# A change to a kernel

A Trainium2 kernel in raw Bass. Each change is traced through the code before it is run; then its result is given, and at the end why.

## The inputs

From the reference program:

~~~python
kernel_name = 'mk_xattn_ffn_d2_seqx_r8_37a8e2'
~~~

The reference program's inputs, by name, type and shape:

~~~text
x: float32 [16, 56, 256]
ctx_1024: float32 [16, 1500, 128]
L0_xattn_Wq: float32 [256, 256]
L0_xattn_bq: float32 [256]
L0_xattn_Wk: float32 [128, 256]
L0_xattn_bk: float32 [256]
L0_xattn_Wv: float32 [128, 256]
L0_xattn_bv: float32 [256]
L0_xattn_Wkv_dca: float32 [128, 512]
L0_xattn_bkv_dca: float32 [512]
L0_xattn_qn_w: float32 [16]
L0_xattn_qn_b: float32 [16]
L0_xattn_kn_w: float32 [16]
L0_xattn_kn_b: float32 [16]
L0_xattn_kn_dca_w: float32 [16]
L0_xattn_kn_dca_b: float32 [16]
L0_xattn_Wo: float32 [256, 256]
L0_xattn_bo: float32 [256]
L0_ffn_input_ids: int32 [4, 128]
L0_ffn_gate_w: float32 [16, 256]
L0_ffn_gate_b: float32 [16]
L0_ffn_W1: float32 [16, 176, 256]
L0_ffn_W3: float32 [16, 176, 256]
L0_ffn_W2: float32 [16, 256, 176]
L0_ffn_Ws1: float32 [176, 256]
L0_ffn_Ws3: float32 [176, 256]
L0_ffn_Ws2: float32 [256, 176]
L1_xattn_Wq: float32 [256, 2048]
L1_xattn_Wk: float32 [128, 2048]
L1_xattn_Wv: float32 [128, 2048]
L1_xattn_Wo: float32 [2048, 256]
L1_xattn_gq: float32 [128]
L1_xattn_gk: float32 [128]
L1_ffn_w_gate: float32 [832, 256]
L1_ffn_w_up: float32 [832, 256]
L1_ffn_w_down: float32 [256, 832]
~~~

## The kernel

This version passes the check below. Parts that the changes do not touch are left out, as marked.

~~~python
from contextlib import ExitStack
import numpy as np
import concourse.bass as bass
from concourse import mybir
F32 = mybir.dt.float32
BF16 = mybir.dt.bfloat16
F32R = mybir.dt.float32r
U32 = mybir.dt.uint32
ALU = mybir.AluOpType
ACT = mybir.ActivationFunctionType
X = mybir.AxisListType.X
P = 128
B, NQ, D = 16, 56, 256
# ... lines 14 to 17 left out
NK = 12
# ... lines 19 to 30 left out
RING = 4
# ... lines 32 to 36 left out
def first_splits(nc, g, ctx):
    sb = lambda n, s, d=F32: ctx.enter_context(nc.sbuf_tensor(f"n_{n}", s, d))
    N = lambda n: g.sem(f"n_{n}")
# ... lines 40 to 68 left out
def centre_queries(dve, g):
# ... lines 70 to 74 left out
    for n, (t, lo, hi) in enumerate(parts):
        dve.wait_ge(g.wqa_steps, 1 + n)
        dve.scalar_tensor_tensor(out=by_head(t), in0=g.qmean[:, lo:hi].unsqueeze(2).broadcast_to([P, hi - lo, HD0]),
# ... lines 78 to 87 left out
def split_first_weights(dve, g):
# ... lines 89 to 92 left out
    for n, (t, m) in enumerate(((g.kbias, g.bmean), (g.wkv, g.wmean))):
        dve.wait_ge(g.w0_steps, 1 + n)
        dve.scalar_tensor_tensor(out=by_head(t[:, 0:D]), in0=m[:, :, None].broadcast_to([P, H, HD0]),
# ... lines 96 to 104 left out
def phase_keys(nc, g):
    with ExitStack() as ctx:
        sb = lambda n, s, d=F32: ctx.enter_context(nc.sbuf_tensor(f"n_{n}", s, d))
        N = lambda n: g.sem(f"n_{n}")
# ... lines 109 to 123 left out
        scaled, rooted, inverted = N("scaled"), N("rooted"), N("inverted")
# ... lines 125 to 175 left out
        def _(pool):
            def high_y(b, i, pair):
# ... lines 178 to 181 left out
                pool.tensor_tensor(yh[i][:, :], yT[i][:, :], g.ones[:, 0:1].broadcast_to([P, SEQ]), ALU.mult)\
# ... lines 183 to 190 left out
            def step(b, i, pair):
                for j in range(NK):
# ... lines 193 to 204 left out
                    if held(c):
# ... lines 206 to 209 left out
                        pool.tensor_tensor(by_head(khat[0:n, k % KH, :])[:, :, 0:HD0 - 1],
                                           by_head(kb[0:n, k % KB, :])[:, :, 0:HD0 - 1],
                                           rs[0:n, k, :].unsqueeze(2).broadcast_to([n, H, HD0 - 1]), ALU.mult)\
# ... lines 213 to 220 left out
        def _(pe):
            pe.wait_ge(w_split, 2)
            def step(b, i, pair):
                if held(b):
                    pe.wait_ge(y_split, b + 1)
                def squared_heads(j, s):
                    n, unit = rows1(j), 2 * (NK * b + j) + s
                    high, low = yh[i][:, j * P:j * P + n], yl[i][:, j * P:j * P + n]
                    if later(unit - 2):
                        pe.wait_ge(slot_free, unit - 2)
# ... lines 231 to 260 left out
        def _(act):
            def roots(b):
                act.wait_ge(scaled, b + 1)
                act.activation(g.rk[:, b, :, :], g.rk[:, b, :, :], ACT.Sqrt).then_inc(rooted, 1)
            def step(b, i, pair):
                for j in range(NK):
                    def squares(s):
                        n, unit = rows1(j), 2 * (NK * b + j) + s
                        act.wait_ge(prod, unit + 1)
                        if later(unit - 2):
                            act.wait_ge(sq_free, unit - 2)
# ... lines 272 to 304 left out
        def _(dve):
            dve.memset(eps0[:, :], 1e-6).then_inc(set_up, 1)
            dve.memset(g.rk[:, :, NK - 1, :], 1.0).then_inc(set_up, 1)
            dve.memset(v1[1][:, :, :, :], 1.0).then_inc(set_up, 1)
            dve.wait_ge(set_up, 6)
            def scale(b):
                dve.wait_ge(sq_free, 2 * NK * (b + 1))
                dve.tensor_scalar(g.rk[:, b, :, :], g.rk[:, b, :, :], 1.0 / HD1, 1e-5, ALU.mult, ALU.add)\
                    .then_inc(scaled, 1)
            def invert(b, j):
                dve.reciprocal(g.rk[:, b, j:j + 3, :], g.rk[:, b, j:j + 3, :]).then_inc(inverted, 1)
            def step(b, i, pair):
                for j in range(NK):
                    def sums(s):
                        n, unit = rows1(j), 2 * (NK * b + j) + s
                        dve.wait_ge(slot_free, unit + 1)
                        dve.tensor_reduce(g.rk[0:n, b, j, 8 * s:8 * s + 8],
# ... lines 322 to 402 left out
def phase_queries0(nc, g):
# ... lines 404 to 406 left out
    with ExitStack() as ctx:
        sb = lambda n, s, d=F32: ctx.enter_context(nc.sbuf_tensor(f"q0_{n}", s, d))
        S = lambda n: g.sem(f"q0_{n}")
# ... lines 410 to 415 left out
        normed, scaled, d_ready, d_psum, high, split = [
            S(n) for n in ("normed", "scaled", "d_ready", "d_psum", "high", "split")]
# ... lines 418 to 489 left out
        def _(dve):
# ... lines 491 to 502 left out
            def biased(s):
                dve.wait_ge(q_psum, s + 1)
                dve.tensor_tensor(of(z, s), ps[s][0:TT, :].rearrange("p (a n) -> p a n", a=GT),
                                  g.qrow[0:TT, 0:1, :].broadcast_to([TT, GT, D]), ALU.add).then_inc(z_ready, 1)
# ... lines 507 to 509 left out
            def normalise(s):
# ... lines 511 to 513 left out
                dve.tensor_tensor(by_head(of(z, s)), by_head(of(z, s)),
                                  ss[:, s, :].unsqueeze(2).broadcast_to([TT, GT * H, HD0]), ALU.mult).then_inc(normed, 1)
                dve.wait_ge(normed, s + 1)
                dve.tensor_tensor(of(zs, s), of(z, s), prod[0:TT, :, :].broadcast_to([TT, GT, D]), ALU.mult).then_inc(scaled, 1)
                dve.wait_ge(scaled, s + 1)
                heads = by_head(of(zs, s))
                dve.tensor_tensor(by_head(of(zd, s)), heads, heads[:, :, HD0 - 1:HD0].broadcast_to([TT, GT * H, HD0]),
# ... lines 521 to 542 left out
def phase_dca(nc, g):
    NKD = B * DCA
    GB = 4
    with ExitStack() as ctx:
        sb = lambda n, s, d=F32: ctx.enter_context(nc.sbuf_tensor(f"d_{n}", s, d))
        S = lambda n: g.sem(f"d_{n}")
# ... lines 549 to 565 left out
        v_psum, v_ready, s_psum, s_max, s_ready, p_ready, p_sum, p_inv, pn_ready = [
            S(n) for n in ("v_psum", "v_ready", "s_psum", "s_max", "s_ready", "p_ready", "p_sum", "p_inv", "pn_ready")]
# ... lines 568 to 578 left out
        def _(pe):
# ... lines 580 to 601 left out
            def scores(n):
                if n >= 2:
                    pe.wait_ge(s_ready, n - 1)
# ... lines 605 to 638 left out
        def _(act):
# ... lines 640 to 642 left out
            def exponentials(n):
                act.wait_ge(s_ready, n + 1)
# ... lines 645 to 658 left out
        def _(pool):
            pool.memset(eps[:, :], 1e-6).then_inc(eps_set, 1)
            pool.wait_ge(y_in, 16)
            pool.tensor_copy(yrep[:, :, :, :], ydT[:, :].rearrange("p (b k) -> p b k", b=B).unsqueeze(2)
                             .broadcast_to([P, B, 8, DCA])).then_inc(rep_ready, 1)
        @block.vector
        def _(dve):
            kh = kk[:, :, :].rearrange("p t (h d) -> p (t h) d", d=HD0)
            sh = ksq[:, :, :].rearrange("p t (h d) -> p (t h) d", d=HD0)
            wide = lambda col: col.unsqueeze(2).broadcast_to([P, 2 * H, HD0])
# ... lines 669 to 682 left out
            def masked_values(n):
                dve.wait_ge(v_psum, n + 1)
                dve.tensor_tensor(vm[:, 2 * n:2 * n + 2, :].rearrange("p b (a c) -> p (b a) c", a=2),
                                  pv[:, :].rearrange("p (a c) -> p a c", a=4),
                                  g.blk[:, :].unsqueeze(1).broadcast_to([P, 4, P]), ALU.mult).then_inc(v_ready, 1)
# ... lines 688 to 693 left out
            for half in range(2):
                dve.tensor_tensor(km[:, half, :, :, :],
                                  kT[:, half, :].rearrange("p (b k) -> p b k", b=B).unsqueeze(2).broadcast_to([P, B, 8, DCA]),
                                  g.hmask[:, :].unsqueeze(1).unsqueeze(3).broadcast_to([P, B, 8, DCA]), ALU.mult)\
                   .then_inc(km_ready, 1)
            p3 = lambda n: pr[n % 2][:, :, :, :].rearrange("p b h k -> p (b h) k")
            along = lambda col: col.unsqueeze(2).broadcast_to([NQ, GB * H, DCA])
            def shift(n):
# ... lines 702 to 707 left out
                dve.tensor_tensor(p3(n), s3, along(smax[n % 2][:, :]), ALU.subtract).then_inc(s_ready, 1)
# ... lines 709 to 730 left out
def split_wq(pool, g, c):
    w, high, low = g.wq[c % 2][:, :, :], g.wqh[c % 2][:, :, :], g.wql[c % 2][:, :, :]
    pool.wait_ge(g.wq_in[c % 2], 16 * (c // 2) + 16)
    pool.tensor_tensor(high, w, g.ones[:, 0:1].unsqueeze(1).broadcast_to([P, 2, HC * HD1]), ALU.mult).then_inc(g.wq_high, 1)
    pool.wait_ge(g.wq_high, c + 1)
    pool.tensor_tensor(low, w, high, ALU.subtract).then_inc(g.wq_split, 1)
def phase_queries1(nc, g):
# ... lines 738 to 741 left out
    with ExitStack() as ctx:
        sb = lambda n, s, d=F32: ctx.enter_context(nc.sbuf_tensor(f"q1_{n}", s, d))
        S = lambda n: g.sem(f"q1_{n}")
# ... lines 745 to 800 left out
        def _(pool):
# ... lines 802 to 805 left out
            def key_weights_of(c):
# ... lines 807 to 809 left out
                pool.tensor_tensor(wkh[c % 2][:, :, :], wk[c % 2][:, :, :], g.ones[:, 0:1].unsqueeze(1).broadcast_to([P, HC, C]),
# ... lines 811 to 833 left out
        def _(pe):
# ... lines 835 to 857 left out
            def back(v, c, h, half):
# ... lines 859 to 868 left out
            for u in range(UNITS + BACK):
# ... lines 870 to 873 left out
                if piece(u):
                    back(*piece(u))
# ... lines 876 to 917 left out
        def _(dve):
# ... lines 919 to 927 left out
            def normalise(u):
# ... lines 929 to 933 left out
                dve.tensor_tensor(by_head(qn[u % 4]), by_head(pq[u % 4][0:TT, :]),
                                  ss[:, u % 4, :].unsqueeze(2).broadcast_to([TT, HC, HD1]), ALU.mult).then_inc(q_normed, 1)
# ... lines 936 to 941 left out
            def scale_keys(c):
                if c == 0:
                    dve.wait_ge(sc_in, 32)
                    dve.tensor_scalar(scale[:, 2:3], scale[:, 0:1], scale[:, 1:2], HD1 ** -0.5,
                                      ALU.mult, ALU.mult).then_inc(sc_ready, 1)
                    dve.wait_ge(sc_ready, 2)
                dve.wait_ge(wk_in[c % 2], 16 * (c // 2) + 16)
                dve.tensor_scalar(wk[c % 2][:, :, :], wk[c % 2][:, :, :], scale[:, 2:3], None, ALU.mult).then_inc(wk_scaled, 1)
            def first_low(n):
                dve.wait_ge(q0_high, n + 1)
                cols = slice(2 * NQ * n, 2 * NQ * (n + 1))
                dve.tensor_tensor(g.Ql[:, cols], qo[place[n]][:, 0, :], g.Qh[:, cols], ALU.subtract).then_inc(q0_split, 1)
            def low_outputs(n):
                dve.wait_ge(copied, 8 * n + 8)
                dve.tensor_tensor(qo[place[n]][:, batches(1), :].bitcast(F32R), qo[place[n]][:, batches(1), :],
                                  qe[place[n]][:, batches(1), :], ALU.subtract).then_inc(dve_lowered, 1)
            for u in range(UNITS + BACK):
                if 0 <= u - 1 < UNITS:
                    normalise(u - 1)
                if 0 <= u - HL < UNITS:
                    low(u - HL)
                if u < UNITS:
                    sums(u)
                if u < UNITS and u % NT == 3:
                    scale_keys(u // NT)
                if piece(u) and piece(u)[0] % 4 == 2:
                    first_low(piece(u)[0] // 4)
                if piece(u) and piece(u)[0] % 4 == 3 and piece(u)[0] // 4 >= SHARED:
                    low_outputs(piece(u)[0] // 4)
def first_context(nc, g, ctx):
    sb = lambda n, s, d=F32: ctx.enter_context(nc.sbuf_tensor(f"a1_{n}", s, d))
    g.yh, g.yl = [[sb(f"{n}0", [P, SEQ], F32R)] for n in ("yh", "yl")]
    g.y1 = [sb(f"y1{i}", [P, NK, C + 1]) for i in range(2)]
    g.Qh, g.Ql = [sb(f"{n}0", [P, HQ], F32R) for n in ("Qh", "Ql")]
    g.ys_in, g.y1_in = [[g.sem(f"a1_{n}_in{i}") for i in range(2)] for n in ("ys", "y1")]
    g.q_stored = [g.sem(f"q1_stored{i}") for i in range(2)]
def output_weights(nc, g, ctx):
    sb = lambda n, s: ctx.enter_context(nc.sbuf_tensor(f"p1_{n}", s, F32))
    g.S0, g.M = sb("S0", [P, NK, HQ]), sb("M", [P, H, D])
    for m, n in ((g.yh, "yh"), (g.yl, "yl")):
        m.append(ctx.enter_context(nc.sbuf_tensor(f"a1_{n}1", [P, SEQ], F32R)))
    g.wv = sb("wv", [P, H, C])
    g.ot0 = g.S0[:, 0:B // 2, :]
    g.wo_in, g.wv_in, g.ot0_in = g.sem("p1_wo_in"), g.sem("p1_wv_in"), g.sem("p1_ot0_in")
    g.o_stored = g.sem("p1_o_stored")
def load_rows(sp, g, b, i):
    sp.dma_start(g.y1[i][:, 0:NK - 1, 0:C],
                 g.a["ctx"][b, 0:(NK - 1) * P, :].rearrange("(j p) c -> p j c", p=P)).then_inc(g.y1_in[i], 16)
    sp.dma_start(g.y1[i][0:KR1, NK - 1, 0:C],
                 g.a["ctx"][b, (NK - 1) * P:SEQ, :]).then_inc(g.y1_in[i], 16)
def load_split(sp, g, b, i):
    sp.dma_start(g.yh[i][:, :].bitcast(F32), g.yhdram[b]).then_inc(g.ys_in[i], 16)
    sp.dma_start(g.yl[i][:, :].bitcast(F32), g.yldram[b]).then_inc(g.ys_in[i], 16)
def load_first_context(sp, g):
    load_split(sp, g, 0, 0)
    for i in range(2):
        load_rows(sp, g, i, i)
def phase_attention1(nc, g):
    rows = lambda j: P if j < NK - 1 else KR1
    LAG = 5
    SC = 2 * NK
    USES = SC + 2
    SPREAD = 3
    SLOT = 2 * SPREAD + 2
    slot_of = lambda unit: unit + (2 if unit >= SLOT else 0)
    OI = [(0, 3), (3, 6), (6, 7)]
    TI = [(0, 4), (4, 7)]
    DVE_END = (10, 11)
    DVE_LAST = (0, 2, 3, 5, 7, 8, 10)
# ... lines 1011 to 1016 stand in the diff
        two = lambda n, s, d=F32: [sb(f"{n}{i}", s, d) for i in range(2)]
        yh, yl, y1, ys_in, y1_in = g.yh, g.yl, g.y1, g.ys_in, g.y1_in
        mb2, Qh, Ql = sb("mb2", [P, HQ]), [g.Qh, sb("Qh1", [P, HQ], F32R)], [g.Ql, sb("Ql1", [P, HQ], F32R)]
        S = [g.S0, sb("S1", [P, NK, HQ])]
        mx, mb = two("mx", [P, HQ]), sb("mb", [P, HQ])
        mcol, diag, ones = sb("mcol", [P, FT]), sb("diag", [P, HQ], F32R), sb("ones", [P, P], F32R)
        rden, on, oT = sb("rden", [P, FT]), sb("on", [P, FT, C]), sb("oT", [P, HQ])
        ring = [ctx.enter_context(nc.psum_tensor(f"a1_ring{i}", [P, 512], F32)) for i in range(RING)]
        tb = ctx.enter_context(nc.psum_tensor(f"a1_tb", [P, 512], F32))
        ob = [ctx.enter_context(nc.psum_tensor(f"a1_ob{i}", [P, 512], F32)) for i in range(3)]
        N = lambda n: g.sem(f"a1_{n}")
        one_set = N("one_set")
        s_ready, s_scaled, mx_ready = N("s_ready"), N("s_scaled"), N("mx_ready")
        mT_ready, mT_taken, diag_ready = N("mT_ready"), N("mT_taken"), N("diag_ready")
        mb_psum, mb_ready, shifted = N("mb_psum"), N("mb_ready"), N("shifted")
        p_ready, p_used = N("p_ready"), N("p_used")
        rden_ready, on_ready = N("rden_ready"), N("on_ready")
        oT_ready, oT_copied, stored = N("oT_ready"), N("oT_copied"), g.o_stored
        dve_shifted = N("dve_shifted")
        m_psum, m_copied, act_scaled = N("m_psum"), N("m_copied"), N("act_scaled")
        block = ctx.enter_context(nc.Block())
        from_ = lambda b, least: not isinstance(b, int) or b >= least
        by_act = lambda unit: sum(2 * j + 1 <= unit for j in ACT_HALF)
        def steps(step):
            step(0, 0, 0, True, True, False, False)
            step(1, 0, 1, True, True, True, False)
            yield
            step(B - 2, B // 2 - 1, 0, True, True, True, True)
            step(B - 1, B // 2 - 1, 1, True, False, True, True)
            step(B, B // 2, 0, False, False, True, True)
            step(B + 1, B // 2, 1, False, False, False, True)
        @block.sync
        def _(sp):
            def load_next(b, i):
                if from_(b, 2):
                    sp.wait_ge(s_ready, SC * (b - 1))
                load_split(sp, g, b, i)
                for q, dram in ((Qh[i], g.qhdram), (Ql[i], g.qldram)):
                    rows_of = dram[:, :, b, :] if isinstance(b, int) else dram[:, :, bass.ds(b, 1), :][:, :, 0]
                    sp.dma_start(q[:, :].bitcast(F32).rearrange("p (n q) -> p n q", n=NG),
                                 rows_of.rearrange("n p q -> p n q")).then_inc(ys_in[i], 16)
            def refill(b, i):
                sp.wait_ge(p_used, NK * (b - 1))
                load_rows(sp, g, b, i)
            for i in range(2):
                sp.wait_ge(g.q_stored[i], 16 * NG)
            load_next(1, 1)
            sp.dma_start(g.wv[:, :, :], g.a["L1_WvT"].rearrange("h d c -> d h c")).then_inc(g.wv_in, 16)
            sp.dma_start(g.M[:, :, :], g.a["L1_Wo"].rearrange("h d n -> d h n")).then_inc(g.wo_in, 16)
            load_next(2, 0)
            with sp.Fori(0, B // 2 - 2) as u:
                for i in range(2):
                    load_next(2 * u + 3 + i, 1 - i)
                    refill(2 * u + 2 + i, i)
            load_next(B - 1, 1)
            refill(B - 2, 0)
            refill(B - 1, 1)
            sp.wait_ge(p_used, NK * (B - 1))
            sp.wait_ge(stored, 16 * (B // 2))
            sp.dma_start(g.ot0, od[0:B // 2].rearrange("b c n -> c b n")).then_inc(g.ot0_in, 16)
        @block.tensor
        def _(pe):
            def step(b, pair, i, front, nxt, back, end):
                def scores(j):
                    n = rows(j)
                    if j == 0:
                        pe.wait_ge(ys_in[i], 64 * pair + (64 if i else 32))
                    first = isinstance(b, int) and b == 0
                    for half in range(2):
                        use = slot_of(2 * j + half)
                        r = (USES * i + use) % RING
                        if use < 4:
                            if from_(b, 1):
                                pe.wait_ge(s_scaled, SC * b - 3 + use)
                        elif use in (SLOT + 4, SLOT + 5):
                            if from_(b, 1):
                                pe.wait_ge(mb_ready, 2 * (b - 1) + use - SLOT - 3)
                        else:
# ... lines 1095 to 1100 stand in the diff
                        dst = ring[r][0:n, 0:HALF]
                        high, low = yh[i][:, j * P:j * P + n], yl[i][:, j * P:j * P + n]
                        pe.matmul(dst, high, Qh[i][:, cols], start=True, stop=False)
                        pe.matmul(dst, high, Ql[i][:, cols], start=False, stop=False)
                        mm = pe.matmul(dst, low, Qh[i][:, cols], start=False, stop=True)
                        mm.then_inc(s_ready, 1)
                def output(bb, j, k_):
                    n = rows(j)
                    pe.wait_ge(p_ready, NK * bb + j + 1)
                    for k, (lo, hi) in enumerate(OI):
                        for q in range(lo, hi):
                            mm = pe.matmul(ob[k][:, (q - lo) * (C + 1):(q - lo + 1) * (C + 1)],
                                           S[k_][0:n, j, q * P:(q + 1) * P], y1[k_][0:n, j, :],
                                           start=(j == 0 and q == lo), stop=(j == NK - 1),
                                           skip_group_check=True)
                    mm.then_inc(p_used, 1)
                def maxima(k):
                    if k:
                        pe.wait_ge(mT_taken, 2 * (b - 1) + 1)
                    else:
                        pe.wait_ge(mx_ready, NK * b)
                        if from_(b, 3):
                            pe.wait_ge(oT_copied, 2 * (b - 2))
                    lo, hi = TI[k]
                    for q in range(lo, hi):
                        mm = pe.transpose(tb[:, (q - lo) * P:(q - lo + 1) * P], mx[1 - i][:, q * P:(q + 1) * P], g.ident[:, :])
                    mm.then_inc(mT_ready, 1)
                def spread():
                    if isinstance(b, int) and b == 1:
                        pe.wait_ge(one_set, 3)
                    for half in range(2):
                        pe.wait_ge(diag_ready, FT * b - (0 if half else FT - TI[0][1]))
                        if front:
                            pe.wait_ge(s_scaled, SC * b + SLOT - 4 + half + 1)
                        pe.matmul(ring[(USES * i + SLOT + half) % RING][:, 0:HALF], ones[:, :],
                                  diag[:, half * HALF:(half + 1) * HALF], start=True, stop=True).then_inc(mb_psum, 1)
                def transposes_out(k):
                    lo, hi = TI[k]
                    pe.wait_ge(on_ready, 3 * (b - 1))
                    if k:
                        pe.wait_ge(oT_copied, 2 * (b - 2) + 1)
                    else:
                        pe.wait_ge(mT_taken, 2 * b if back else 2 * B)
                    for q in range(lo, hi):
                        mm = pe.transpose(tb[:, (q - lo) * P:(q - lo + 1) * P], on[:, q, :], g.ident[:, :])
                    mm.then_inc(oT_ready, 1)
                def weights(lo, hi):
                    for m in range(lo, hi):
                        if m == 0:
                            pe.wait_ge(g.wo_in, 16)
                            pe.wait_ge(g.wv_in, 16)
                        if m >= 3:
                            pe.wait_ge(m_copied, m - 2)
                        for k in range(2):
                            mm = pe.matmul(ob[m % 3][:, k * D:(k + 1) * D], g.wv[:, 2 * m + k, :], g.M[:, 2 * m + k, :],
                                           start=True, stop=True)
                        mm.then_inc(m_psum, 1)
                for j in range(NK):
                    if front:
                        scores(j)
                    if isinstance(b, int) and b == 1 and j in WEIGHTS:
                        weights(*WEIGHTS[j])
                    if back and j == 1:
                        maxima(0)
                    if end and j < LAG:
                        for t in ((NK - LAG - 1 + j,) if j < LAG - 1 else (NK - 2, NK - 1)):
                            output(b - 2, t, i)
                    if back and j == 1:
                        maxima(1)
                    if back and j == SPREAD:
                        spread()
                    if back and j > LAG:
                        if j == LAG + 1:
                            pe.wait_ge(y1_in[1 - i], 32 * (pair + i))
                            if isinstance(b, int) and b == 1:
                                pe.wait_ge(m_copied, NM)
                            if from_(b, 2):
                                pe.wait_ge(on_ready, 3 * (b - 1))
                        output(b - 1, j - LAG - 1, 1 - i)
                    if end and j in (LAG + 1, LAG + 2):
                        transposes_out(j - LAG - 1)
            pe.wait_ge(one_set, 2)
            s = steps(step)
            next(s)
            with pe.Fori(0, B // 2 - 2) as u:
                for i in range(2):
                    step(2 * u + 2 + i, u + 1, i, True, True, True, True)
            for _ in s:
                pass
        @block.vector
        def _(dve):
            for i in range(2):
                dve.memset(y1[i][:, :, C:C + 1], 1.0).then_inc(one_set, 1)
            def shift(b, k, j, by):
                n = rows(j)
                dve.tensor_tensor(S[k][0:n, j, :], S[k][0:n, j, :], by[0:n, :], ALU.subtract).then_inc(dve_shifted, 1)
            def normalise(b):
                for k, (lo, hi) in enumerate(OI):
                    den = ob[k][:, 0:(hi - lo) * (C + 1)].rearrange("p (a n) -> p a n", n=C + 1)
                    ins = dve.reciprocal(rden[:, lo:hi], den[:, :, C])
                ins.then_inc(rden_ready, 1)
                dve.wait_ge(rden_ready, b - 1)
                for k, (lo, hi) in enumerate(OI):
                    den = ob[k][:, 0:(hi - lo) * (C + 1)].rearrange("p (a n) -> p a n", n=C + 1)
                    dve.tensor_tensor(on[:, lo:hi, :], den[:, :, 0:C],
                                      rden[:, lo:hi].unsqueeze(2).broadcast_to([P, hi - lo, C]), ALU.mult)\
                       .then_inc(on_ready, 1)
            def reduced(b, k):
                lo, hi = TI[k]
                dve.wait_ge(mT_ready, 2 * (b - 1) + k + 1)
                dve.tensor_reduce(mcol[:, lo:hi], tb[:, 0:(hi - lo) * P].rearrange("p (a n) -> p a n", n=P),
                                  X, ALU.max).then_inc(mT_taken, 1)
            def step(b, pair, i, front, nxt, back, end):
                first, last = (isinstance(b, int) and b == v for v in (0, B))
                if last:
                    shift(B - 2, i, DVE_END[0], mb)
                for j in range(NK):
                    n = rows(j)
                    if last and j == 2:
                        shift(B - 2, i, DVE_END[1], mb)
                        dve.wait_ge(mb_ready, 2 * B)
                    if last and j >= 2:
                        for k in DVE_LAST[0:2] if j == 2 else DVE_LAST[2:] if j == LAG + 1 else ():
                            shift(B - 1, 1 - i, k, mb2)
                    if end and j == LAG:
                        dve.wait_ge(p_used, NK * (b - 1))
                        if from_(b, 3):
                            dve.wait_ge(oT_ready, 2 * (b - 2))
                        normalise(b)
# ... lines 1230 to 1236 stand in the diff
                            dve.tensor_tensor(
                                S[i][0:n, j, half * HALF:(half + 1) * HALF].rearrange("p (h q) -> p h q", h=8),
                                ring[r][0:n, 0:HALF].rearrange("p (h q) -> p h q", h=8),
                                rk.unsqueeze(2).broadcast_to([n, 8, NQ]), ALU.mult).then_inc(s_scaled, 1)
                    if back and j == 1:
                        reduced(b, 0)
                    if front and j == 1:
                        if first:
                            for k in range(2):
                                dve.wait_ge(g.q_stored[k], 16 * NG)
                            dve.tensor_copy(ones[:, :], g.ones[:, :]).then_inc(one_set, 1)
                        dve.wait_ge(s_scaled, SC * b + 4)
                        dve.tensor_tensor(mx[i][:, :], S[i][:, 0, :], S[i][:, 1, :], ALU.max).then_inc(mx_ready, 2)
                    if back and j == 1:
                        reduced(b, 1)
                    if front and j >= 2:
# ... lines 1253 to 1258 stand in the diff
                    dve.sem_inc(s_scaled, len(ACT_HALF))
            s = steps(step)
            next(s)
            with dve.Fori(0, B // 2 - 2) as u:
                for i in range(2):
                    step(2 * u + 2 + i, u + 1, i, True, True, True, True)
            for _ in s:
                pass
        @block.gpsimd
        def _(pool):
            def step(b, pair, i, front, nxt, back, end):
                last = isinstance(b, int) and b == B
                for j in range(NK):
                    n = rows(j)
                    if back and not (last and j in DVE_LAST) and not (isinstance(b, int) and b == B - 1 and j in DVE_END):
                        if j == 0 or last and j == 1:
                            pool.wait_ge(mb_ready, 2 * b)
                        pool.tensor_tensor(S[1 - i][0:n, j, :], S[1 - i][0:n, j, :], (mb2 if last else mb)[0:n, :], ALU.subtract)\
                            .then_inc(shifted, 1)
            s = steps(step)
            next(s)
            with pool.Fori(0, B // 2 - 2) as u:
                for i in range(2):
                    step(2 * u + 2 + i, u + 1, i, True, True, True, True)
            for _ in s:
                pass
        @block.scalar
        def _(act):
            def step(b, pair, i, front, nxt, back, end):
# ... lines 1288 to 1295 stand in the diff
                def weights(lo, hi):
                    for m in range(lo, hi):
                        act.wait_ge(m_psum, m + 1)
                        act.activation(g.M[:, 2 * m:2 * m + 2, :].rearrange("p a n -> p (a n)"), ob[m % 3][:, :], ACT.Copy)\
                           .then_inc(m_copied, 1)
                joined = isinstance(b, int) and b == 1
                if isinstance(b, int) and b == 0:
                    for j in ACT_HALF:
                        scaled(j)
                if joined:
                    weights(*WEIGHTS[0])
                    weights(*WEIGHTS[2])
                if back:
                    for k, (lo, hi) in enumerate(TI):
                        act.wait_ge(mT_taken, 2 * (b - 1) + k + 1)
                        for q in range(lo, hi):
                            act.activation(diag[:, q * P:(q + 1) * P], g.ident[:, :], ACT.Copy, scale=mcol[:, q:q + 1])\
                               .then_inc(diag_ready, 1)
                    if from_(b, 2) and not last:
                        act.wait_ge(shifted, NK * (b - 1))
                    for half in range(2):
                        r = (USES * i + SLOT + half) % RING
                        act.wait_ge(mb_psum, 2 * (b - 1) + half + 1)
                        act.activation((mb2 if last else mb)[:, half * HALF:(half + 1) * HALF], ring[r][:, 0:HALF], ACT.Copy)\
                           .then_inc(mb_ready, 1)
                for j in range(NK):
                    n = rows(j)
                    if joined and j in (0, 1):
                        weights(*WEIGHTS[j + 4])
                    if back:
                        if ended and j in DVE_END:
                            act.wait_ge(dve_shifted, DVE_END.index(j) + 1)
                        elif last and j in DVE_LAST:
                            act.wait_ge(dve_shifted, len(DVE_END) + DVE_LAST.index(j) + 1)
# ... lines 1330 to 1335 stand in the diff
                        if k == 0 and from_(b, 3):
                            act.wait_ge(stored, 16 * (b - 2))
                        act.wait_ge(oT_ready, 2 * (b - 2) + k + 1)
                        act.activation(oT[:, lo * P:hi * P], tb[:, 0:(hi - lo) * P], ACT.Copy).then_inc(oT_copied, 1)
                        if k:
                            act.wait_ge(oT_copied, 2 * (b - 1))
                            act.dma_start(od[b - 2], oT[:, :]).then_inc(stored, 16)
            s = steps(step)
            next(s)
            with act.Fori(0, B // 2 - 2) as u:
                for i in range(2):
                    step(2 * u + 2 + i, u + 1, i, True, True, True, True)
            for _ in s:
                pass
def first_keys(nc, g, ctx):
    sb = lambda n, s: ctx.enter_context(nc.sbuf_tensor(f"a0_{n}", s, F32))
    g.kT, g.qc = sb("kT", [P, 2, SEQ0]), [sb(f"qc{i}", [P, 4, NQ]) for i in range(2)]
    g.v1 = [sb(f"v1{i}", [P, NK, H, HD0 + 1]) for i in range(2)]
    g.octx, g.od = sb("octx", [P, 4, B, NQ]), sb("od", [P, 2, T])
    g.sel32, g.den1 = sb("sel32", [2 * NQ, 4, P]), sb("den1", [P, P])
    g.wr, g.wo = sb("wr", [P, 4, D]), sb("wo", [P, 2, D])
    g.bv, g.bo = sb("bv", [P, 2, 2]), sb("bo", [TT, D])
    g.c0_in, g.w_in, g.b_in = [g.sem(f"a0_{n}") for n in ("c_in", "w_in", "b_in")]
    g.kT_in, g.v_in, g.qc_in = g.sem("a0_kT_in"), *[[g.sem(f"a0_{n}_in{i}") for i in range(2)] for n in ("v", "qc")]
def load_keys(sp, g, b):
    sp.dma_start(g.kT[:, :, :], g.kTdram[b]).then_inc(g.kT_in, 16)
def load_values(sp, g, b, i):
    sp.dma_start(g.v1[i][:, :, :, :].rearrange("p j h d -> p (j h d)"), g.vdram[b]).then_inc(g.v_in[i], 16)
def load_first_keys(sp, g):
    load_keys(sp, g, 0)
    load_values(sp, g, 0, 0)
    for i in range(2):
        sp.dma_start(g.qc[i][:, :, :], g.qcdram[i]).then_inc(g.qc_in[i], 16)
    sp.dma_start(g.sel32[:, :, :], g.a["sel"]).then_inc(g.c0_in, 16)
    sp.dma_start(g.den1[:, :], g.a["den1"]).then_inc(g.c0_in, 16)
    sp.dma_start(g.wr[:, :, :], g.a["L0_WoR"]).then_inc(g.w_in, 16)
    sp.dma_start(g.wo[:, :, :], g.a["L0_Wo"]).then_inc(g.w_in, 16)
    sp.dma_start(g.bv[:, :, :], g.a["bv0"]).then_inc(g.b_in, 16)
    sp.dma_start(g.bo[:, :], g.a["bo0"]).then_inc(g.b_in, 16)
def phase_attention0(nc, g):
    rows = lambda j: P if j < NK - 1 else KR0
    CHUNKS = [(0, CHUNK), (CHUNK, 2 * CHUNK), (2 * CHUNK, SEQ0)]
    BETWEEN = {6: (6, 7)}
    BEHIND = {0: (0, 1), 2: (2, 3), 4: (4, 5), 8: (10, 11)}
    LAST = {6: (8, 9)}
    QP, PV = 2 * NQ, 2
    with ExitStack() as ctx:
        sb = lambda n, s, d=F32: ctx.enter_context(nc.sbuf_tensor(f"a0_{n}", s, d))
        two = lambda n, s, d=F32: [sb(f"{n}{i}", s, d) for i in range(2)]
        N = lambda n: g.sem(f"a0_{n}")
        kT, qc, v1, octx, kT_in, v_in, qc_in = g.kT, g.qc, g.v1, g.octx, g.kT_in, g.v_in, g.qc_in
        kh, kl = two("kh", [P, 2, SEQ0], F32R), two("kl", [P, 2, SEQ0], F32R)
        QH, QL, QM = [two(n, [P, 2, HALF], F32R) for n in ("QH", "QL", "QM")]
        pr = sb("pr", [P, 4, 2, HALF])
        sel32, den1, sel = g.sel32, g.den1, sb("sel", [QP, 4, P], F32R)
        mpart, mcol, dm = sb("mpart", [QP, 3, 8]), sb("mcol", [QP, 8]), sb("dm", [QP, 8, QP], F32R)
        osum, rec = sb("osum", [P, 4 * NQ]), sb("rec", [P, 4 * NQ])
        pre = [ctx.enter_context(nc.psum_tensor(f"a0_pre{i}", [P, 2, 512], F32)) for i in range(2)]
        sc = [ctx.enter_context(nc.psum_tensor(f"a0_sc{i}", [P, 512], F32)) for i in range(3)]
        ob = ctx.enter_context(nc.psum_tensor("a0_ob", [P, 512], F32))
        c_in, sel_set, ob_zero = g.c0_in, N("sel_set"), N("ob_zero")
        k_high, k_low, qh_built, ql_built = N("k_high"), N("k_low"), N("qh_built"), N("ql_built")
        pre_psum, pre_max, m_ready, dm_ready, mrow, qm_ready = [
            N(n) for n in ("pre_psum", "pre_max", "m_ready", "dm_ready", "mrow", "qm_ready")]
        s_ready, p_ready, p_used = N("s_ready"), N("p_ready"), N("p_used")
        o_copied, den_ready, rec_ready, o_ready = N("o_copied"), N("den_ready"), N("rec_ready"), N("o_ready")
        block = ctx.enter_context(nc.Block())
        held = lambda b: not isinstance(b, int) or 0 <= b < B
        later = lambda n: not isinstance(n, int) or n > 0
        def run(engine, step):
# ... lines 1406 to 1413 left out
        def _(sp):
            def step(p, i, pair):
                if held(p + 1) and held(p):
                    if later(p):
                        sp.wait_ge(p_used, NK * p)
# ... lines 1419 to 1433 left out
        def _(pe):
# ... lines 1435 to 1461 left out
            def scores(b, i, j):
                n, t = rows(j), NK * b + j
# ... lines 1464 to 1467 left out
                for half in range(2):
# ... lines 1469 to 1475 left out
                    pe.matmul(dst, low[:, half], QM[i][:, half, :], start=False, stop=True).then_inc(s_ready, 1)
            def products(b, i, pair, j):
                n, t = rows(j), NK * b + j
# ... lines 1479 to 1488 left out
                mm.then_inc(p_used, 1)
# ... lines 1490 to 1522 left out
        def _(act):
            def high(b, i, chunk):
                lo, hi = CHUNKS[chunk]
                act.wait_ge(kT_in, 16 * b + 16)
                if chunk == 0 and later(b - 1):
                    act.wait_ge(s_ready, 2 * NK * (b - 1))
                act.activation(kh[i][:, :, lo:hi], kT[:, :, lo:hi], ACT.Copy).then_inc(k_high, 1)
            def step(p, i, pair):
                for s in range(NK):
                    if held(p):
                        n, t = rows(s), NK * p + s
                        for unit in range(2):
                            act.wait_ge(s_ready, 2 * t + unit + 1)
                            if unit == 0 and later(t - 3):
                                act.wait_ge(p_used, t - 3)
                            act.activation(pr[0:n, s % 4, unit, :], sc[(2 * s + unit) % 3][0:n, 0:HALF], ACT.Exp).then_inc(p_ready, 1)
# ... lines 1539 to 1542 left out
        def _(pool):
# ... lines 1544 to 1547 left out
            def spread(dst, i, n, half):
                return pool.tensor_tensor(dst[i][:, half, :].rearrange("p (h q) -> p h q", h=8),
                                          qc[i][:, 2 * half + n, :].unsqueeze(1).broadcast_to([P, 8, NQ]),
                                          g.hmask[:, :].unsqueeze(2).broadcast_to([P, 8, NQ]), ALU.mult)
# ... lines 1552 to 1557 left out
            def spread_low(b, i, half):
                if half == 0 and later(b - 1):
                    pool.wait_ge(s_ready, 2 * NK * (b - 1))
# ... lines 1561 to 1585 left out
        def _(dve):
# ... lines 1587 to 1594 left out
            def step(p, i, pair):
                for s in range(0, NK, 2):
                    if s == PV and held(p - 1):
                        dve.wait_ge(p_used, NK * p)
# ... lines 1599 to 1604 left out
                    if s == NK - 2 and held(p + 1):
# ... lines 1606 to 1612 left out
                        dve.scalar_tensor_tensor(out=dm[:, :, :], in0=mcol[:, :].unsqueeze(2).broadcast_to([QP, 8, QP]),
                                                 scalar=-1.0,
                                                 in1=g.ident[0:QP, 0:QP].unsqueeze(1).broadcast_to([QP, 8, QP]),
                                                 op0=ALU.mult, op1=ALU.mult).then_inc(dm_ready, 1)
                    if s == NK - 2 and held(p + 1):
                        b = p + 1
                        if later(b - 1):
                            dve.wait_ge(s_ready, 2 * NK * (b - 1))
# ... lines 1621 to 1628 left out
def phase_project0(nc, g):
    with ExitStack() as ctx:
        sb = lambda n, s, d=F32: ctx.enter_context(nc.sbuf_tensor(f"p0_{n}", s, d))
        N = lambda n: g.sem(f"p0_{n}")
# ... lines 1633 to 1653 left out
        def _(dve):
# ... lines 1655 to 1659 left out
            dve.tensor_tensor(g.x[:, :, :], g.x[:, :, :], bo[:, :].unsqueeze(1).broadcast_to([TT, NT, D]), ALU.add)\
# ... lines 1661 to 1666 left out
def phase_project1(nc, g):
# ... lines 1668 to 1673 left out
    with ExitStack() as ctx:
        sb = lambda n, s, d=F32: ctx.enter_context(nc.sbuf_tensor(f"p1_{n}", s, d))
        N = lambda n: g.sem(f"p1_{n}")
# ... lines 1677 to 1686 left out
        sum_ready, back, added = [N(n) for n in ("sum_ready", "back", "added")]
# ... lines 1688 to 1697 left out
        def _(pe):
# ... lines 1699 to 1717 left out
            for m in range(NT // 2):
# ... lines 1719 to 1724 left out
                mm.then_inc(back, 1)
# ... lines 1726 to 1750 left out
        def _(dve):
# ... lines 1752 to 1774 left out
            for m in range(NT // 2):
                dve.wait_ge(back, m + 1)
                xs = g.x[:, 2 * m:2 * m + 2, :]
                dve.tensor_tensor(xs, xs, ps[m][0:TT, :].rearrange("p (a n) -> p a n", a=2), ALU.add).then_inc(added, 1)
def phase_moe(nc, g):
    SLOTS = E * CAP
    NOE = 99.0
    with ExitStack() as ctx:
        sb = lambda n, s, d=F32: ctx.enter_context(nc.sbuf_tensor(f"m_{n}", s, d))
        N = lambda n: g.sem(f"m_{n}")
# ... lines 1785 to 1791 left out
        rows = sb("rows", [TT, 2, NT, D + 1])
# ... lines 1793 to 1802 left out
        yg = rows[:, :, :, 0:D]
# ... lines 1804 to 1819 left out
        from_ = lambda e, least: not isinstance(e, int) or e >= least
# ... lines 1821 to 1854 left out
        def _(pool):
            pool.wait_ge(c_in, 16 * 6)
            pool.tensor_copy(rows[:, :, :, D], pair_id[:, :, :]).then_inc(rows_ready, 1)
            pool.tensor_tensor(rows[:, 1, :, 0:D], g.xn[:, :, :], g.ones[0:TT, 0:1].unsqueeze(1).broadcast_to([TT, NT, D]),
# ... lines 1859 to 1862 left out
            for t in range(NT):
                for k in range(2):
                    pool.indirect_dma_start(
                        out=xbuf, out_offset=bass.IndirectOffsetOnAxis(ap=su[:, k * NT + t:k * NT + t + 1], axis=0),
                        in_=rows[:, k, t, :], in_offset=None).then_inc(scattered, 16)
# ... lines 1868 to 1877 left out
        def _(pe):
# ... lines 1879 to 1900 left out
            for t in reversed(range(NT - 1)):
                mm = pe.matmul(ps[0][0:TT, (t + 1) * E:NT * E].rearrange("p (t e) -> p t e", e=E), g.ones[0:TT, 0:TT],
                               A[:, t:t + 1, :].broadcast_to([TT, NT - 1 - t, E]), start=False, stop=(t == 0),
# ... lines 1904 to 1916 left out
            def step(n, pair, i):
                if at_stage(n, 0):
                    pe.wait_ge(x_in[i], 16 * pair + 16)
                    if from_(n, 2):
# ... lines 1921 to 1924 left out
                if at_stage(n, 1):
                    e = n - 1
                    pe.wait_ge(xT_ready, e + 1)
                    if from_(n, 3):
# ... lines 1929 to 1934 left out
                if at_stage(n, 2):
                    e = n - 2
                    pe.wait_ge(h_ready, e + 1)
                    if from_(n, 4):
# ... lines 1939 to 1941 left out
                if at_stage(n, 3):
                    e = n - 3
                    pe.wait_ge(hT_ready, 2 * (e + 1))
                    if from_(n, 5):
# ... lines 1946 to 1959 left out
        def _(act):
            act.activation(rows[:, 0, :, 0:D], g.xn[:, :, :], ACT.Copy).then_inc(rows_ready, 1)
# ... lines 1962 to 1975 left out
            def step(n, pair, i):
                if at_stage(n, 1):
                    e = n - 1
                    act.wait_ge(gu_psum, e + 1)
                    if from_(n, 3):
                        act.wait_ge(gated, e - 1)
                    act.activation(th[1 - i][:, :], bGU[1 - i][:, 0:FF], ACT.Tanh, scale=0.5).then_inc(e_tanh, 1)
                if at_stage(n, 2):
                    e = n - 2
                    act.wait_ge(hT_psum, e + 1)
                    if from_(n, 4):
# ... lines 1987 to 1989 left out
                if at_stage(n, 3):
                    e = n - 3
                    act.wait_ge(y_psum, e + 1)
                    if from_(n, 5):
# ... lines 1994 to 2003 left out
        def _(dve):
# ... lines 2005 to 2009 left out
            def bt(col):
                return col.unsqueeze(2).broadcast_to([TT, NT, E])
            def be(row):
                return row.unsqueeze(1).broadcast_to([TT, NT, E])
# ... lines 2014 to 2071 left out
            dve.tensor_tensor(a3(w), a3(w), den[:, :].unsqueeze(1).broadcast_to([TT, 2, NT]), ALU.mult).then_inc(side, 1)
# ... lines 2073 to 2086 left out
            def step(n, pair, i):
                if at_stage(n, 0):
# ... lines 2089 to 2092 left out
                    if from_(n, 2):
                        dve.wait_ge(gu_psum, n - 1)
                    dve.tensor_copy(xeT[i][:, :], bT[i][:, 0:2 * P]).then_inc(xT_ready, 1)
                if at_stage(n, 1):
                    e = n - 1
                    dve.wait_ge(e_tanh, e + 1)
                    if from_(n, 3):
# ... lines 2100 to 2151 left out
def phase_bitlinear(nc, g):
    with ExitStack() as ctx:
        sb = lambda n, s, d=F32: ctx.enter_context(nc.sbuf_tensor(f"b_{n}", s, d))
        N = lambda n: g.sem(f"b_{n}")
# ... lines 2156 to 2226 left out
        def _(act):
            def tanh(t, first):
                act.wait_ge(gu_psum, t + 1)
                if first:
# ... lines 2231 to 2326 left out
def build(nc, a, out):
    with ExitStack() as ctx:
# ... lines 2329 to 2333 left out
        g.rk = sb("rk", [P, B, NK, H])
# ... lines 2335 to 2379 left out
def laid_out(i):
    rows = lambda w: w.reshape(2, P, -1).transpose(1, 0, 2)
# ... lines 2382 to 2388 left out
    last = lambda w: np.broadcast_to(w[-1:], (P,))
# ... lines 2390 to 2401 left out
    a = {
# ... lines 2403 to 2405 left out
        "qrow": np.broadcast_to(qrow, (P, 3, D)), "blk": same,
        "hmask": (head[:, None] == np.arange(8)[None, :]).astype(np.float32),
        "low": np.triu(np.ones((TT, TT), np.float32), 1),
        "L0_Wk": wk0, "L0_Wkd": wkd, "L0_Wvd": wvd, "ydT": i["ctx_1024"][:, SEQ - DCA:].transpose(2, 0, 1).reshape(C, B * DCA), "bk0": np.broadcast_to(bk0, (P, D)), "bkd": bkd[None],
        "sel": sel, "den1": den1, "cols0": cols,
        "L0_Wq": rows(i["L0_xattn_Wq"]),
        "L0_Wv": wv0,
        "bv0": np.stack([bv0.reshape(2, P).T, bvd.reshape(2, P).T], 1), "L0_Wo": rows(i["L0_xattn_Wo"]),
        "L0_WoR": woR.reshape(P, 4, D),
        "bo0": np.broadcast_to(i["L0_xattn_bo"], (TT, D)),
# ... lines 2416 to 2425 left out
    a["gw"] = rows(i["L0_ffn_gate_w"].T)
    a["gb"] = np.broadcast_to(i["L0_ffn_gate_b"], (TT, E))
    a["eid"] = np.broadcast_to(np.arange(E, dtype=np.float32) - 99, (TT, E))
    token = np.arange(NT)[None, None, :] * TT + np.arange(TT)[:, None, None]
    a["WgT"], a["WuT"] = rows(i["L1_ffn_w_gate"].T), rows(i["L1_ffn_w_up"].T)
# ... lines 2431 to 2452 left out
~~~

## The check

Each version is built for the chip and then run in the instruction-level simulator with its race detector on. The run must end, and the outputs must be finite and agree with the reference within bounds. A version can fail by a data race, a semaphore race, a deadlock, NaN or inf, wrong values, a read of memory that it has not written, or a refusal by the build. The simulator fills memory that was never written with NaN and refuses most reads of bytes that still belong to an earlier tile.

## Change 1, to the kernel above

~~~diff
--- before.py
+++ after.py
@@ -1011,6 +1011,8 @@
     NM = H // 2
     WEIGHTS = {0: (0, 2), 2: (2, 4), 4: (4, 6), 5: (6, NM)}
     ACT_HALF = range(2, NK, 2)
+    ACT_LATER = (5, 7, 9)
+    scaled_by_act = lambda b, j: 8 * len(ACT_LATER) * (b - 1) + 8 * (len(ACT_HALF) + ACT_LATER.index(j) + 1)
     od = g.odram
     with ExitStack() as ctx:
         sb = lambda n, s, d=F32: ctx.enter_context(nc.sbuf_tensor(f"a1_{n}", s, d))
@@ -1095,6 +1097,8 @@
                             unit = use - 4 if use < SLOT + 4 else use - 6
                             if first and unit % 2 and unit // 2 in ACT_HALF:
                                 pe.wait_ge(act_scaled, 8 * (ACT_HALF.index(unit // 2) + 1))
+                            elif not first and unit % 2 and unit // 2 in ACT_LATER:
+                                pe.wait_ge(act_scaled, scaled_by_act(b, unit // 2))
                             else:
                                 pe.wait_ge(s_scaled, SC * b + unit + 1 - (by_act(unit) if first else 0))
                         cols = slice(half * HALF, (half + 1) * HALF)
@@ -1230,7 +1234,9 @@
                     if front:
                         if from_(b, 2):
                             dve.wait_ge(p_used, NK * (b - 2) + j + 1)
-                        for half in range(1 if first and j in ACT_HALF else 2):
+                        if not first and j in ACT_LATER:
+                            dve.sem_inc(s_scaled, 1)
+                        for half in range(1 if j in (ACT_HALF if first else ACT_LATER) else 2):
                             r = (USES * i + slot_of(2 * j + half)) % RING
                             dve.wait_ge(s_ready, SC * b + 2 * j + half + 1)
                             rk = g.rk[0:n, b, j, 8 * half:8 * half + 8]
@@ -1253,6 +1259,8 @@
                         dve.wait_ge(s_scaled, SC * b + 2 * j + 2 - (by_act(2 * j + 1) if first else 0))
                         if first and j in ACT_HALF:
                             dve.wait_ge(act_scaled, 8 * (ACT_HALF.index(j) + 1))
+                        elif not first and j in ACT_LATER:
+                            dve.wait_ge(act_scaled, scaled_by_act(b, j))
                         dve.wait_ge(mx_ready, NK * b + j)
                         dve.tensor_tensor(mx[i][0:n, :], mx[i][0:n, :], S[i][0:n, j, :], ALU.max).then_inc(mx_ready, 1)
                 if first:
@@ -1288,8 +1296,10 @@
                 ended, last = (isinstance(b, int) and b == v for v in (B - 1, B))
                 by_pool = lambda j: j + 1 - sum(k <= j for k in (DVE_LAST if last else DVE_END if ended else ()))
                 def scaled(j):
-                    n, r = rows(j), slot_of(2 * j + 1) % RING
-                    act.wait_ge(s_ready, 2 * j + 2)
+                    n, r = rows(j), (USES * i + slot_of(2 * j + 1)) % RING
+                    if from_(b, 2):
+                        act.wait_ge(p_used, NK * (b - 2) + j + 1)
+                    act.wait_ge(s_ready, SC * b + 2 * j + 2)
                     for h in range(8):
                         act.activation(S[i][0:n, j, HALF + h * NQ:HALF + (h + 1) * NQ], ring[r][0:n, h * NQ:(h + 1) * NQ],
                                        ACT.Copy, scale=g.rk[0:n, b, j, 8 + h:9 + h]).then_inc(act_scaled, 1)
@@ -1330,6 +1340,8 @@
                         else:
                             act.wait_ge(shifted, NK * (b - 1) + by_pool(j) - (len(DVE_END) if last else 0))
                         act.activation(S[1 - i][0:n, j, :], S[1 - i][0:n, j, :], ACT.Exp).then_inc(p_ready, 1)
+                    if front and back and j + 5 in ACT_LATER:
+                        scaled(j + 5)
                     if end and j in (LAG - 2, LAG - 1):
                         k = j - LAG + 2
                         lo, hi = TI[k]
~~~

### Trace

1. The diff, hunk by hunk.
 - Constants: `ACT_LATER = (5, 7, 9)` and a count function `scaled_by_act`.
 - PE `scores`: the wait before reusing a ring bank. For batches after the first, odd units of tiles 5, 7 and 9 wait on `act_scaled`.
 - DVE scaling: for those tiles a bare `dve.sem_inc(s_scaled, 1)`, then only half 0 is scaled.
 - DVE maxima: an added wait on `act_scaled`.
 - ACT `scaled`: general ring index, `p_used` and `s_ready` waits; it writes the second half of `S[i]`.
 - ACT loop: `scaled(j + 5)` after the exponential of tiles 0, 2 and 4, when `front and back`.

2. Counts of `act_scaled`. Batch 0 runs `scaled` for 2, 4, 6, 8, 10, eight increments each: 40. At b = 1 `scaled_by_act(1, 5)` = 0 + 8*(5+0+1) = 48, then 56 and 64. At b = 2 it gives 24 + 48 = 72, which follows 64. At b = 15 the base is 336 and tile 9 reaches 400. `front and back` holds for b = 1 to 15, each adding 24, so 40 + 15*24 = 400. The increments come from ACT alone in program order, so the counts agree.

3. Ring index in ACT. `USES` = 26, `RING` = 4, so 26*i mod 4 is 0 or 2. PE writes `(USES * i + use) % RING` with `use = slot_of(2 * j + half)`, and ACT now uses the same expression. For j = 5, half 1: unit 11, slot 13, bank 1 for i = 0 and bank 3 for i = 1. They match. The operands (ScalarE from PSUM to SBUF, a per-partition scale column) are legal: the engine reads PSUM and takes `[128,1]` pointer scales.

4. Does ACT write `S[i]` tile j before the old contents are consumed? `act.wait_ge(p_used, NK * (b - 2) + j + 1)` is the wait DVE itself uses. At b = 2, j = 5 it is 6, reached by `output(0, 5, ...)` in step 1. That closes the overwrite, and `s_ready` >= 24*b + 12 covers the PSUM read.

5. Could the new ACT waits form a cycle? At b = 2, `scaled(5)` follows Exp of tile 0 and needs PE unit 11, use 13, which waits `mb_ready` >= 2*1 + 13 - 8 - 3 = 4. ACT issues those `mb` copies before its loop. `scaled(7)` needs PE unit 15, use 17, which waits `act_scaled` for unit 11, already behind ACT; the PE's `output(b - 1, 0, ...)` at j = 6 needs Exp of tile 0. `scaled(9)` needs unit 19, after outputs 0 to 2 and after `transposes_out(1)`, which needs the `oT_copied` that ACT issues at j = 3. `scaled(9)` stands at j = 4, after that copy. No cycle appears.

6. Count of `s_scaled` in DVE at a later batch, j = 5. Before it, tile 4 ended with `dve.wait_ge(s_scaled, SC * b + 2 * j + 2 ...)` = 24b + 10, so every earlier increment has landed and the value is exactly 24b + 10. Then `dve.sem_inc(s_scaled, 1)` makes it 24b + 11, and the half 0 `tensor_tensor` makes it 24b + 12 on completion. The total per batch stays 24, and the increments have one order, so no semaphore ambiguity arises there.

7. What does 24b + 11 now mean to the readers? PE waits per unit with `SC * b + unit + 1`. For unit 10 (tile 5, half 0) `unit % 2` is 0, so the new `elif` does not apply and the wait is `s_scaled` >= 24b + 11. In the previous code that value came from the half 0 `tensor_tensor`. Now it comes from the `sem_inc`, which stands before that operation and even before its `dve.wait_ge(s_ready, SC * b + 2 * j + half + 1)`.

8. Which PE write uses that wait? Unit 14 (tile 7, half 0) has use 16; `unit = use - 6` = 10. At i = 0 its bank is 16 % 4 = 0. Unit 10 has use 12, bank 12 % 4 = 0. At i = 1 both are bank 2. So PE unit 14 may write with `start=True` the bank that DVE's half 0 of tile 5 still has to read.

9. Does another wait order that read before the write? The PE items between unit 10 and unit 14:
 - Unit 11 waits `mb_ready`, from ACT.
 - Unit 12 (use 14) waits unit 8: 24b + 9. Unit 13 (use 15) waits unit 9: 24b + 10. Both precede the `sem_inc`.
 - `output(b - 1, 0, ...)` at j = 6 waits `p_ready`, from Exp of tile 0, which depends on the pool's subtraction with `mb`, not on tile 5.
 - `on_ready` >= 3(b-1) comes from `normalise(b)`, placed at `j == LAG` before the front code of tile 5. `transposes_out(0)` waits also on `mT_taken`, from `reduced` at j = 1.
 - At b = 1 `y1_in` and `m_copied` come from DMA and ACT.
 None needs the half 0 read of tile 5. The DVE's later wait at 24b + 12 is on DVE itself and does not hold back PE's write of unit 14.

10. Same place at tiles 7 and 9. Unit 14 is waited for by use 20 (unit 18) with 24b + 15, met by the `sem_inc` of tile 7. Unit 18 is waited for by use 24 (unit 22) with 24b + 19, met by tile 9's. Both have the same gap. The odd units, by contrast, wait on `act_scaled` and are covered.

11. Remaining readers. `spread` waits 24b + 5 or 6, before tile 5. The next batch's first four uses wait 24b - 3 onwards, units 20 to 23, after all three early increments have been made up. The maxima wait on both 24b + 2j + 2 and `act_scaled`, so `S[i]` is whole when read.

12. Weighing. The counts, the bank indices, the ACT ordering and the absence of a cycle all hold. The fault is the early `sem_inc`: from batch 1 on, PE may overwrite a ring bank with nothing ordering it after the DVE read. The Trainium skill's PSUM page says a TensorE write and a VectorE read of one bank and quadrant at once is a collision, which hardware does not arbitrate. Wrong scores could follow, but the unordered access is present on every schedule and the race detector should meet it first. The forecast is a data race on the ring banks.

Verdict before the run: it fails with a data race (chance of passing: 4 in 100).

### Result

The version failed with a data race.

~~~text
PsumBankConflict: PSUM bank conflict (core 0): PE WRITE(a1_ring2) and the earlier DVE READ(a1_ring2) both use PSUM bank 2, partitions 0-31, and nothing orders them: the earlier instruction is DVE instruction #1562 and engine PE is only synchronized with DVE instructions through #1560.
Prior Instruction I-16974 : DVE TensorTensor wait:S[a1_s_ready]>=35 out=[dt.float32@a1_S1_set+4480:[[10752, 128], [1, 448]]] in=[dt.float32@a1_ring2_set:[[512, 128], [1, 448]], dt.float32@rk_set+272:[[3072, 128], [1, 8], [0, 56]]] op=AluOpType.mult  update:S[a1_s_scaled]++1
Current Instruction I-15492 :  PE Matmult wait:S[a1_s_scaled]>=35 out=[dt.float32@a1_ring2_set:[[512, 128], [1, 448]]] in=[dt.float32r@a1_Qh1_set:[[896, 128], [1, 448]], dt.float32r@a1_yh1_set+896:[[1500, 128], [1, 128]]] start_tensor_calc=True stop_tensor_calc=False tile_size=(128, 128) tile_position=(0, 0) 
~~~

## Trying a fix

Steps 7 to 9 found it: PE passes `a1_s_scaled` >= 35 (24 + 11, batch 1, unit 14) on the early `sem_inc`, while DVE still reads `a1_ring2` for unit 10. The make-up increment must follow that read's completion, hence a wait before it; this mends tiles 7 and 9 too.

~~~diff
--- before.py
+++ after.py
@@ -1235,6 +1235,4 @@
                         if from_(b, 2):
                             dve.wait_ge(p_used, NK * (b - 2) + j + 1)
-                        if not first and j in ACT_LATER:
-                            dve.sem_inc(s_scaled, 1)
                         for half in range(1 if j in (ACT_HALF if first else ACT_LATER) else 2):
                             r = (USES * i + slot_of(2 * j + half)) % RING
@@ -1245,4 +1243,7 @@
                                 ring[r][0:n, 0:HALF].rearrange("p (h q) -> p h q", h=8),
                                 rk.unsqueeze(2).broadcast_to([n, 8, NQ]), ALU.mult).then_inc(s_scaled, 1)
+                        if not first and j in ACT_LATER:
+                            dve.wait_ge(s_scaled, SC * b + 2 * j + 1)
+                            dve.sem_inc(s_scaled, 1)
                     if back and j == 1:
                         reduced(b, 0)
~~~

The value 24b + 2j + 1 now comes only from the half 0 operation, so PE units 14, 18 and 22 follow the reads of their banks. The make-up increment is ordered behind it and the total stays 24 per batch. The new wait depends only on DVE work already issued, so it adds no cycle. The remaining risk is a second fault in the new ACT work that the first one hid; its counts and banks agree. Chance of passing: 90 in 100.

The patched version passed the check.

The run confirms the forecast, and the patch cures the fault. It keeps the whole change: for these tiles the maxima's `wait_ge` on `s_scaled` came next on DVE and already waited for half 0. By the code, raising PE's threshold by one for the even units of tiles 5, 7 and 9 would also have done. The new wait was not tested apart from the moved increment, and the patched version was not run on a chip.

## Why change 1 failed

A count proves that an operation has finished only if the count cannot be reached without that operation. This follows from the meaning of `wait_ge`, which waits for a value and not for the instruction that raised it. Before the change, `.then_inc(s_scaled, 1)` on the half 0 `tensor_tensor` supplied the value that PE waits for.

A run on a chip could go wrong too: the Trainium skill's PSUM page says that a collision in one bank and quadrant is not arbitrated and can return wrong data, and an earlier overwrite would give wrong scores.

The trace in hindsight. The forecast was right. Steps 6 to 8 decided it, and they hold. The message names the i = 1 case. Recounted: 40 + 15*24 = 400 for `act_scaled`, bank 12 % 4 = 16 % 4 = 0 at i = 0, and (26 + 12) % 4 = (26 + 16) % 4 = 2 at i = 1. The pass of the patched version, which keeps the ACT hunks, settles for the simulator the doubts of steps 4 and 5 on overwriting and cycles. Tiles 7 and 9, step 10, had the same gap by the code; the moved lines cover all three, since they test `j in ACT_LATER`.

To carry over. When work moves off an engine and a bare increment fills its place in a count, check which thresholds that increment alone now meets, and whether a reader takes one as proof that a later operation has finished.
